# A change to a kernel

A Trainium2 kernel in Tile. Each change is traced through the code before it is run; then its result is given, and at the end why.

## The inputs

From the reference program:

~~~python
kernel_name = 'mk_sandwich_d1_jaxref_r2_320b6b'
_drawn_inputs = setup_inputs
def setup_inputs(seed: int=0):
    np.random.seed(seed)
    _w = jnp.asarray
    def _L0_attn_setup():
        import jax, jax.numpy as jnp
        import numpy as np
        D_MODEL = 512
        NUM_HEADS = 16
        HEAD_DIM = D_MODEL // NUM_HEADS
        ALPHA = 1.0
        key = jax.random.key(seed)
        ks = jax.random.split(key, 9)
        B, T, D = (2, 1024, D_MODEL)
        s = 1.0 / np.sqrt(D)
        inp = {'x': jax.random.normal(ks[0], (B, T, D), dtype=jnp.float32), 'Wq': jax.random.uniform(ks[1], (D, D), jnp.float32, -s, s), 'bq': jax.random.uniform(ks[2], (D,), jnp.float32, -s, s), 'Wk': jax.random.uniform(ks[3], (D, D), jnp.float32, -s, s), 'bk': jax.random.uniform(ks[4], (D,), jnp.float32, -s, s), 'Wv': jax.random.uniform(ks[5], (D, D), jnp.float32, -s, s), 'bv': jax.random.uniform(ks[6], (D,), jnp.float32, -s, s), 'Wo': jax.random.uniform(ks[7], (D, D), jnp.float32, -s, s), 'bo': jax.random.uniform(ks[8], (D,), jnp.float32, -s, s)}
        return inp
    _L0_attn_in = _L0_attn_setup()
    def _L0_ffn_setup():
        import jax, jax.numpy as jnp
        import numpy as np
        IN_FEATURES = 512
        ACT_BITS = 4
        def _hadamard(size: int) -> np.ndarray:
            h = np.array([[1.0]], dtype=np.float64)
            while h.shape[0] < size:
                h = np.block([[h, h], [h, -h]])
            return (h / np.sqrt(size)).astype(np.float32)
        def _quantize_activations(x, bits=ACT_BITS):
            pos = 2 ** (bits - 1) - 1
            neg = 2 ** (bits - 1)
            scale = jnp.clip(jnp.max(jnp.abs(jax.lax.stop_gradient(x)), axis=-1, keepdims=True), 1e-05) / pos
            q = jnp.clip(jnp.round(x / scale), -neg, pos) * scale
            return x + jax.lax.stop_gradient(q - x)
        def _ternary_quantize_ste(w):
            scale = jnp.clip(jnp.mean(jnp.abs(jax.lax.stop_gradient(w)), axis=1, keepdims=True), 1e-05)
            n = w / scale
            tern = jnp.where(n > 0.5, 1.0, jnp.where(n < -0.5, -1.0, 0.0))
            q = tern * scale
            return w + jax.lax.stop_gradient(q - w)
        key = jax.random.key(seed)
        k1, k2 = jax.random.split(key)
        x = jax.random.normal(k1, (8, 4096, IN_FEATURES), dtype=jnp.float32)
        bound = 1.0 / np.sqrt(IN_FEATURES)
        weight = jax.random.uniform(k2, (512, IN_FEATURES), dtype=jnp.float32, minval=-bound, maxval=bound)
        return {'x': x, 'weight': weight}
    _L0_ffn_in = _L0_ffn_setup()
    _d = {'L0_attn_x': _L0_attn_in['x'], 'L0_attn_Wq': _L0_attn_in['Wq'], 'L0_attn_bq': _L0_attn_in['bq'], 'L0_attn_Wk': _L0_attn_in['Wk'], 'L0_attn_bk': _L0_attn_in['bk'], 'L0_attn_Wv': _L0_attn_in['Wv'], 'L0_attn_bv': _L0_attn_in['bv'], 'L0_attn_Wo': _L0_attn_in['Wo'], 'L0_attn_bo': _L0_attn_in['bo'], 'L0_ffn_weight': _L0_ffn_in['weight']}
    _x0 = _d['L0_attn_x']
    _d['L0_attn_x'] = jax.random.normal(jax.random.fold_in(jax.random.key(seed), 1), (8, 1024, 512), dtype=_x0.dtype)
    del _x0
    return _d
def setup_inputs(seed=0):
    import zlib
    import numpy as np
    out = dict(_drawn_inputs(seed))
    spreads = {}
    factors = {}
    for name, (base, spread) in spreads.items():
        noise = np.random.default_rng([zlib.crc32(name.encode()), seed]).standard_normal(out[name].shape)
        drawn = base * np.exp(spread * noise) if base else spread * noise
        out[name] = jnp.asarray(drawn.astype(out[name].dtype))
    for name, factor in factors.items():
        out[name] = (out[name] * factor).astype(out[name].dtype)
    return out
~~~

## The kernel

This version passes the check below. Parts that the changes do not touch are left out, as marked.

~~~python
import math
from contextlib import ExitStack
import concourse.bass as bass
import concourse.tile as tile
from concourse import mybir
from concourse.masks import make_identity
from concourse._compat import with_exitstack
F32 = mybir.dt.float32
BF16 = mybir.dt.bfloat16
I32 = mybir.dt.int32
AF = mybir.ActivationFunctionType
ALU = mybir.AluOpType
AX = mybir.AxisListType
P = 128
B, T, D = 8, 1024, 512
H, HD = 16, 32
KD = D // P
CT = 512
NCHUNK = T // CT
TPC = CT // P
HPG = P // HD
NG = H // HPG
EPS = 1e-5
SCALE_MIN = 1e-5
QPOS = 7.0
MASKED = -3.0e38
ROUND = 12582912.0
ROOT_HD = math.sqrt(HD)
SLACK = 1.01
BAND_LIMIT = 12.5
NORM, REST = 4, 14
# ... lines 32 to 47 left out
):
    nc = tc.nc
    PSUM = bass.MemoryType.PSUM
    xf = x.rearrange("b t d -> (b t) d")
    of = out.rearrange("b t d -> (b t) d")
    const = ctx.enter_context(tc.tile_pool(name="const", bufs=1))
    ident = const.tile([P, P], F32, name="ident")
    make_identity(nc, ident)
    ident_bf = const.tile([P, P], BF16, name="ident_bf")
    nc.vector.tensor_copy(ident_bf, ident)
    neghalf = const.tile([P, TPC], F32, name="neghalf")
    nc.gpsimd.memset(neghalf, -0.5)
    round_col = const.tile([P, 1], F32, name="round_col")
    nc.gpsimd.memset(round_col, ROUND)
    half1 = const.tile([P, 1], F32, name="half1")
    nc.gpsimd.memset(half1, 0.5)
    ones = const.tile([P, P], F32, name="ones")
    nc.gpsimd.memset(ones, 1.0)
    decay_cols = const.tile([P, 2, 2], F32, name="decay_cols")
# ... lines 67 to 76 left out
    head_rows = const.tile([P, HD], BF16, name="head_rows")
# ... lines 78 to 80 left out
    bq_sb = const.tile([P, KD], F32, name="bq_sb")
    bk_sb = const.tile([P, KD], F32, name="bk_sb")
    bvT_sb = const.tile([P, KD], F32, name="bvT_sb")
    had_sb = const.tile([P, P], F32, name="had_sb")
    had0_sb = const.tile([P, P], F32, name="had0_sb")
    bqk_step = const.tile([P, 2, 2], F32, name="bqk_step")
    bo2 = const.tile([P, D], F32, name="bo2")
    allmax = const.tile([P, 1], F32, name="allmax")
    nc.gpsimd.memset(allmax, 0.0)
    ternT = const.tile([P, KD, D], BF16, name="ternT")
    wscale_row = const.tile([P, D], F32, name="wscale_row")
    def rstd_of(small, var, n, name):
        r = small.tile([P, n], F32, tag=f"rstd{n}", name=name)
        nc.gpsimd.tensor_scalar(r, var, EPS, None, ALU.add)
        nc.gpsimd.tensor_tensor(r, r, neghalf[:, :n], ALU.pow)
        return r
    def stats(small, src, name):
        st = small.tile([P, 6], F32, tag="st", name=f"st_{name}")
        mv = small.tile([P, 2], F32, tag="mv", name=f"mv_{name}")
        nc.vector.bn_stats(st, src)
        nc.vector.bn_aggr(mv, st)
        return mv
    def norm_in(pools, row0, xnT, t, name):
        xc = pools.row.tile([P, D], F32, tag="xc", name=f"xc_{name}", bufs=2)
# ... lines 105 to 108 left out
        xn = pools.row.tile([P, D], F32, tag="w", name=f"xn_{name}", bufs=1)
        nmr = pools.small.tile([P, 1], F32, tag="nmr", name=f"nmr_{name}")
# ... lines 111 to 114 left out
        pt = pools.ps_m.tile([P, KD, P], F32, tag="pm", name=f"xnT_ps_{name}")
# ... lines 116 to 119 left out
    def project(pools, name, lhs, rhs):
        ps = pools.ps_m.tile([P, D], F32, tag="pm", name=f"{name}_ps")
        for k in range(KD):
            nc.tensor.matmul(ps, lhs(k), rhs(k), start=(k == 0), stop=(k == KD - 1))
        return ps
    def project_qk(pools, which, w, bias_sb, dst, xnT, o, n):
        osl = slice(o * P, (o + 1) * P)
        ps = project(pools, f"{which}_{n}_{o}", lambda k: w[:, k, osl], lambda k: xnT[:, k, :])
        nc.scalar.activation(dst[:, o, :], ps, AF.Identity, bias=bias_sb[:, o : o + 1])
    def project_v(pools, w, v, xnT, t, n):
        tsl = slice(t * P, (t + 1) * P)
        ps = project(pools, f"v_{n}_{t}", lambda k: xnT[:, k, tsl], lambda k: w[:, k, :])
        nc.scalar.copy(v[:, t, :], ps)
    def rest(pools, n, row0, oT, warm=(0, 0, 0), last=False, made=None, homes=("wT", "qi")):
        row, small = pools.row, pools.small
        yield
        xr = row.tile([P, D], F32, tag="u3" if last else "xr", name=f"xr_{n}", bufs=1)
        nc.sync.dma_start(xr, xf[row0, :])
        if not made:
            ps = project(pools, f"o_{n}", oT, lambda k: wo_sb[:, k, :])
        yield
        if made:
            y = made()
        else:
            y = row.tile([P, D], F32, tag="y", name=f"y_{n}", bufs=2)
# ... lines 145 to 147 left out
        ca = small.tile([P, 1], F32, tag="ca", name=f"ca_{n}")
        nc.gpsimd.tensor_scalar(ca, mva[:, 0:1], ra, -1.0, ALU.mult, ALU.mult)
        yield
        x1 = row.tile([P, D], F32, tag="x1", name=f"x1_{n}", bufs=3)
        nc.vector.scalar_tensor_tensor(x1, y, ra, xr, ALU.mult, ALU.add)
        half = D // 2
        u = row.tile([P, D], F32, tag=homes[0], name=f"u_{n}", bufs=1)
# ... lines 155 to 157 left out
        w = row.tile([P, 2, 2, P], F32, tag="w", name=f"w_{n}", bufs=1)
# ... lines 159 to 161 left out
        pt = pools.ps_m.tile([P, KD, P], F32, tag="pm", name=f"wT_ps_{n}")
# ... lines 163 to 166 left out
        wT = row.tile([P, KD, P], F32, tag=homes[0], name=f"wT_{n}", bufs=1)
        nc.scalar.copy(wT, pt)
        yield
        xh = pools.ps_m.tile([P, D], F32, tag="pm", name=f"h_{n}_ps")
# ... lines 171 to 180 left out
        var = small.tile([P, 1], F32, tag="var", name=f"var_{n}")
# ... lines 182 to 184 left out
        rb = small.tile([P, 1], F32, tag="rstd1", name=f"rstd_b_{n}")
# ... lines 186 to 188 left out
        sc = small.tile([P, 1], F32, tag="sc", name=f"sc_{n}")
# ... lines 190 to 192 left out
        isc = small.tile([P, 1], F32, tag="isc", name=f"isc_{n}")
# ... lines 194 to 196 left out
        qf = row.tile([P, D], F32, tag=homes[0], name=f"qf_{n}", bufs=1)
        nc.scalar.activation(qf, xh, AF.Identity, bias=round_col, scale=isc)
        qi = row.tile([P, D], BF16, tag=homes[1], name=f"qi_{n}", bufs=1)
        nc.vector.tensor_scalar(qi, qf, ROUND, QPOS, ALU.subtract, ALU.min)
        yield
        pq = pools.ps_m.tile([P, KD, P], BF16, tag="pm", name=f"qiT_ps_{n}")
# ... lines 203 to 206 left out
        qiT = row.tile([P, KD, P], BF16, tag=homes[1], name=f"qiT_{n}", bufs=1)
# ... lines 208 to 211 left out
        y2 = row.tile(
# ... lines 213 to 218 left out
        cc = small.tile([P, 1], F32, tag="cc", name=f"cc_{n}")
        if last:
            nc.vector.tensor_scalar(mvc[:, 0:1], mvc[:, 0:1], -1.0, None, ALU.mult)
            nc.vector.scalar_tensor_tensor(cc, mvc[:, 0:1], rc, ca, ALU.mult, ALU.add)
            yield
            left, right = slice(0, half), slice(half, D)
            nc.scalar.activation(y2[:, right], y2[:, right], AF.Identity, bias=cc, scale=rc)
            nc.vector.tensor_scalar(y2[:, left], y2[:, left], rc, cc, ALU.mult, ALU.add)
            for cols in (left, right):
                nc.vector.tensor_tensor(y2[:, cols], y2[:, cols], x1[:, cols], ALU.add)
                nc.sync.dma_start(of[row0, cols], y2[:, cols])
            yield
            return
        nc.gpsimd.tensor_scalar(cc, mvc[:, 0:1], rc, -1.0, ALU.mult, ALU.mult)
        nc.gpsimd.tensor_tensor(cc, cc, ca, ALU.add)
        yield
        nc.scalar.activation(y2, y2, AF.Identity, bias=cc, scale=rc)
        nc.gpsimd.tensor_tensor(y2, y2, x1, ALU.add)
        nc.sync.dma_start(of[row0, :], y2)
        yield
    class Pools:
        pass
    class Banks:
        def __init__(self, pool):
            self.pool, self.turn, self.named = pool, 0, None
        def tile(self, shape, dtype, tag, name):
            at, self.named = self.turn if self.named is None else self.named, None
            self.turn = (at + 1) % 3
            return self.pool.tile(shape, dtype, tag=f"{tag}{at}", name=name)
    def band():
        es = ExitStack()
        pools = Pools()
        pools.row = es.enter_context(tc.tile_pool(name="row", bufs=2))
        pools.small = es.enter_context(tc.tile_pool(name="small", bufs=4))
        big = es.enter_context(tc.tile_pool(name="big", bufs=2))
        wts = es.enter_context(tc.tile_pool(name="wts", bufs=1))
        pools.ps_m = Banks(es.enter_context(tc.tile_pool(name="ps_m", bufs=1, space=PSUM)))
        ps_s = es.enter_context(tc.tile_pool(name="ps_s", bufs=1, space=PSUM))
        ps_a = es.enter_context(tc.tile_pool(name="ps_a", bufs=1, space=PSUM))
        small, row = pools.small, pools.row
        class Chunk:
            def __init__(self, at):
                self.at = at
                self.b, self.c = divmod(at, NCHUNK)
                self.n = f"{self.b}_{self.c}"
                self.made = [None, None]
        def norm_tile(ch, t):
            if t == 0:
                ch.xnT = big.tile([P, KD, CT], F32, tag="xnT", name=f"xnT_{ch.n}")
            r0 = ch.b * T + ch.c * CT + t * P
            return norm_in(pools, slice(r0, r0 + P), ch.xnT, t, f"{ch.n}_{t}")
        def norms_of(ch, which, srcs):
            ps = pools.ps_m.tile([P, CT], F32, tag="pm", name=f"n{which}_{ch.n}")
            for g, sq in enumerate(srcs):
                nc.tensor.matmul(
                    ps[g * HD : (g + 1) * HD, :], head_rows, sq, start=True, stop=True
                )
            return ps
        def largest_of(ch, which, ps):
            m = small.tile([P, 1], F32, tag=f"m{which}", name=f"m{which}_{ch.n}")
            nc.vector.tensor_reduce(m, ps, AX.X, ALU.max)
            return m
        def squares(ch, which, src):
            sq = row.tile([P, KD, CT], BF16, tag="sq", name=f"sq{which}_{ch.n}", bufs=1)
            for o in range(0, KD, 2):
                nc.scalar.activation(sq[:, o : o + 2, :], src[:, o : o + 2, :], AF.Square)
            return [sq[:, o, :] for o in range(KD)]
        HB = 2
        HW = HB * P
        class Weight:
            def __init__(self, w, name):
                self.w, self.name = w, name
                self.a11, self.a12 = w[:, :HB, :HW], w[:, HB:, :HW]
                self.a21, self.a22 = w[:, :HB, HW:], w[:, HB:, HW:]
            def combine(self):
                made = []
                for i in (1, 2, 4):
                    made.append(wts.tile([P, HB, HW], F32, name=f"{self.name}_s{i}"))
                s1, s2, s4 = made
                nc.gpsimd.tensor_tensor(s1, self.a21, self.a22, ALU.add)
                nc.gpsimd.tensor_tensor(s2, s1, self.a11, ALU.subtract)
                nc.gpsimd.tensor_tensor(s4, self.a12, s2, ALU.subtract)
                self.parts = {1: self.a11, 2: self.a12, 3: s4, 5: s1, 6: s2}
            def replace(self, engine=nc.gpsimd):
                engine.tensor_tensor(self.a21, self.a11, self.a21, ALU.subtract)
                engine.tensor_scalar(self.a22, self.a22, -1.0, None, ALU.mult)
                self.parts.update({4: self.a22, 7: self.a21})
        class Projections:
            ORDER = (1, 2, 6, 7, 5, 4, 3)
            def __init__(self, ch, before):
                self.ch, self.before, self.done, self.undrained = ch, before, 0, []
                x = ch.xnT
                self.parts = {1: x[:, :HB, :HW], 2: x[:, HB:, :HW], 3: x[:, HB:, HW:]}
                ch.qT = big.tile([P, KD, CT], F32, tag="qT", name=f"qT_{ch.n}")
                ch.kT = big.tile([P, KD, CT], F32, tag="kT", name=f"kT_{ch.n}")
                ch.v = big.tile([P, TPC, D], F32, tag="v", name=f"v_{ch.n}")
            def combine(self, which, engine=nc.gpsimd):
                x = self.ch.xnT
                b11, b12 = x[:, :HB, :HW], x[:, :HB, HW:]
                b21, b22 = x[:, HB:, :HW], x[:, HB:, HW:]
                if which == 0:
                    t = big.tile([P, KD, HB, HW], F32, tag="T", name=f"T_{self.ch.n}", bufs=1)
                    self.t = t
                    engine.tensor_tensor(t[:, 0], b12, b11, ALU.subtract)
                    engine.tensor_tensor(t[:, 1], b22, t[:, 0], ALU.subtract)
                    self.parts.update({5: t[:, 0], 6: t[:, 1]})
                elif which == 1:
                    engine.tensor_tensor(self.t[:, 2], b22, b12, ALU.subtract)
                    self.parts[7] = self.t[:, 2]
                else:
                    engine.tensor_tensor(self.t[:, 3], self.t[:, 1], b21, ALU.subtract)
                    self.parts[4] = self.t[:, 3]
            def product(self):
                kind, at = divmod(self.done, len(self.ORDER))
                self.done += 1
                which = self.ORDER[at]
                name = f"{'qkv'[kind]}{which}_{ch.n}"
                w, x = weights[kind].parts[which], self.parts[which]
                ps = pools.ps_m.tile([P, HB, HW], F32, tag="pm", name=f"{name}_ps")
                for o in range(HB):
                    osl = slice(o * P, (o + 1) * P)
                    for i in range(HB):
                        a, b = (x, w) if kind == 2 else (w, x)
                        nc.tensor.matmul(
                            ps[:, o, :], a[:, i, osl], b[:, i, :], start=(i == 0), stop=(i == HB - 1)
                        )
                self.undrained.append((kind, which, ps, name))
            def drain(self):
                ch = self.ch
                kind, which, ps, name = self.undrained.pop(0)
                dst = (ch.qT, ch.kT, ch.v)[kind]
                lo, hi = slice(0, HB), slice(HB, KD)
                left, right = slice(0, HW), slice(HW, 2 * HW)
                c11, c22 = dst[:, lo, left], dst[:, hi, right]
                c12, c21 = dst[:, lo, right], dst[:, hi, left]
                if kind == 2:
                    c12, c21 = c21, c12
                if which == 1:
                    self.u = row.tile([P, HB, HW], F32, tag="u2", name=f"u2_{name}", bufs=1)
                    if kind == 2:
                        nc.scalar.copy(self.u, ps)
                    else:
                        for o in range(HB):
                            nc.scalar.activation(
                                self.u[:, o, :],
                                ps[:, o, :],
                                AF.Identity,
                                bias=(bq_sb, bk_sb)[kind][:, o : o + 1],
                            )
                elif which == 2:
                    nc.vector.tensor_tensor(c11, ps, self.u, ALU.add)
                elif which == 6:
                    nc.vector.tensor_tensor(self.u, ps, self.u, ALU.add)
                elif which == 7:
                    self.u3 = row.tile([P, HB, HW], F32, tag="u3", name=f"u3_{name}", bufs=1)
                    if kind == 2:
                        nc.vector.tensor_tensor(self.u3, ps, self.u, ALU.add)
                    else:
                        for o in range(HB):
                            nc.vector.scalar_tensor_tensor(
                                self.u3[:, o, :],
                                ps[:, o, :],
                                bqk_step[:, kind, o : o + 1],
                                self.u[:, o, :],
                                ALU.add,
                                ALU.add,
                            )
                elif which == 5:
                    nc.vector.tensor_tensor(c22, ps, self.u3, ALU.add)
                    nc.vector.tensor_tensor(self.u, ps, self.u, ALU.add)
                elif which == 4:
                    nc.vector.tensor_tensor(c21, ps, self.u3, ALU.add)
                else:
                    nc.vector.tensor_tensor(c12, ps, self.u, ALU.add)
            def square(self):
                ch = self.ch
                self.sq = squares(ch, "k", ch.kT) if self.done >= 14 else squares(ch, "q", ch.qT)
            def bound(self):
                self.which = "q" if self.done < 14 else "k"
                self.norms = norms_of(self.ch, self.which, self.sq)
            def largest(self):
                if self.which == "q":
                    self.ch.mq = largest_of(self.ch, "q", self.norms)
                else:
                    self.ch.mk = largest_of(self.ch, "k", self.norms)
                    self.multiply()
            def multiply(self):
                ch, before = self.ch, self.before
                if ch.c:
                    mk = small.tile([P, 1], F32, tag="mkb", name=f"mkb_{ch.n}")
                    nc.vector.tensor_tensor(mk, ch.mk, before.mk, ALU.max)
                    mb = small.tile([P, 1], F32, tag="mb", name=f"mb_{ch.n}")
# ... lines 411 to 415 left out
                m2 = small.tile([P, 1], F32, tag="m2", name=f"m2_{ch.n}")
                nc.vector.tensor_tensor(m2, ch.mq, mk, ALU.mult)
                self.diag = diagonal(m2, ch.n)
            def shift(self, engine=nc.gpsimd):
                ch = self.ch
                shift = small.tile([P, 1], F32, tag="shift", name=f"shift_{ch.n}")
                nc.gpsimd.tensor_tensor(shift, spread_max(self.diag, ch.n), half1, ALU.pow)
                engine.tensor_scalar(shift, shift, -SLACK, -0.5, ALU.mult, ALU.add)
                engine.tensor_scalar(shift, shift, ROUND, None, ALU.add)
                engine.tensor_scalar(shift, shift, ROUND, None, ALU.subtract)
                ch.bias = small.tile([P, 2, 2], F32, tag="bias", name=f"bias_{ch.n}")
                engine.tensor_scalar(ch.bias, decay_cols, shift, None, ALU.add)
        class Output:
            def __init__(self, ch, half):
                x = ch.oT[half]
                self.n = f"{ch.n}_{half}"
                self.b11, self.b12 = x[:, :HB, :P], x[:, :HB, P:]
                self.b21, self.b22 = x[:, HB:, :P], x[:, HB:, P:]
                self.y = [None, None]
                ch.made[half] = self
            def combine(self, which):
                if which == 0:
                    self.t0 = row.tile([P, HB, P], F32, tag="t0", name=f"t0_{self.n}", bufs=1)
                    nc.gpsimd.tensor_tensor(self.t0, self.b12, self.b11, ALU.subtract)
                elif which == 1:
                    self.t1 = row.tile([P, HB, P], F32, tag="t1", name=f"t1_{self.n}", bufs=1)
                    nc.gpsimd.tensor_tensor(self.t1, self.b22, self.t0, ALU.subtract)
                    nc.gpsimd.tensor_tensor(self.b12, self.b22, self.b12, ALU.subtract)
                    self.parts = {
                        1: self.b11, 2: self.b21, 3: self.b22, 5: self.t0, 6: self.t1, 7: self.b12,
                    }
                else:
                    nc.vector.tensor_tensor(self.b21, self.t1, self.b21, ALU.subtract)
                    self.parts[4] = self.b21
            def products(self, *which):
                name = "_".join(map(str, which))
                ps = pools.ps_m.tile([P, 2, HW], F32, tag="pm", name=f"o{name}_{self.n}_ps")
                for at, i in enumerate(which):
                    for k in range(HB):
                        nc.tensor.matmul(
                            ps[:, at, :],
                            self.parts[i][:, k, :],
                            wo.parts[i][:, k, :],
                            start=(k == 0),
                            stop=(k == HB - 1),
                        )
                self.ps = {i: ps[:, at, :] for at, i in enumerate(which)}
            def drain(self, which):
                ps = self.ps[which]
                left, right = slice(0, HW), slice(HW, D)
                add = nc.vector.tensor_tensor
                if which in (2, 5):
                    tt = which // 5
                    self.y[tt] = row.tile(
                        [P, D], F32, tag="y", name=f"y_{self.n}_{tt}", bufs=2
                    )
                if which == 1:
                    self.u = row.tile([P, HW], F32, tag="ou", name=f"ou_{self.n}", bufs=1)
# ... lines 474 to 476 left out
                elif which == 6:
                    add(self.u, ps, self.u, ALU.add)
                    self.u3 = row.tile([P, HW], F32, tag="ou3", name=f"ou3_{self.n}", bufs=1)
# ... lines 480 to 489 left out
        def diagonal(col, n):
            diag = row.tile([P, P], F32, tag="diag", name=f"diag_{n}", bufs=1)
            nc.vector.tensor_scalar(diag, ident, col, None, ALU.mult)
            return diag
        def spread_max(diag, n):
            ps = pools.ps_m.tile([P, P], F32, tag="pm", name=f"m_ps_{n}")
            nc.tensor.matmul(ps, ones, diag, start=True, stop=True)
            m = small.tile([P, 1], F32, tag="spread", name=f"spread_{n}")
            nc.vector.tensor_reduce(m, ps, AX.X, ALU.max)
            return m
        class Unit:
            def __init__(self, ch, before, u):
                self.ch, self.before = ch, before
                self.half, self.g = divmod(u, NG)
                self.oT = ch.oT[self.half]
                self.n = f"{ch.n}_{self.half}_{self.g}"
                self.first = ch.c == 0 and self.half == 0
                self.both = None
            def keys(self, which):
                m = 2 * self.half + which
                return (self.before, TPC - 1) if m < 0 else (self.ch, m)
            PARTS = ((0, 0, 2 * P, P), (-1, 0, P, 0), (1, P, P, 3 * P))
            HALF = P // 2
            HALVES = (
                (0, 0, 0, 3), (0, 1, 1, 3), (1, 0, 2, 2), (-1, 1, 0, 2), (-1, 0, 0, 1), (1, 1, 3, 1),
            )
            def parts(self):
                return [p for p in self.PARTS if not (self.first and p[0] < 0)]
            def scores(self):
                ch, g = self.ch, self.g
                q0 = 2 * self.half * P
                hp = self.HALF
                column = {which: sc - qc for which, qc, _, sc in self.PARTS}
                for which, half, first, count in self.HALVES:
                    if self.first and which < 0:
                        continue
                    kc, at = self.keys(which)
                    k0, c0, c1 = at * P + half * hp, first * hp, (first + count) * hp
                    for hh in range(HPG):
                        hsl = slice(hh * HD, (hh + 1) * HD)
                        nc.tensor.matmul(
                            s[half * hp : (half + 1) * hp, hh, column[which] + c0 : column[which] + c1],
                            kc.kT[hsl, g, k0 : k0 + hp],
                            ch.qT[hsl, g, q0 + c0 : q0 + c1],
                            start=True,
                            stop=True,
                            skip_group_check=True,
                        )
                pr = big.tile([P, HPG, 2, 2, P], F32, tag="pr", name=f"pr_{self.n}")
                s5 = s.rearrange("p h (r o c) -> p h r o c", r=2, o=2)
                for own in range(2):
                    r0 = 1 if self.first and not own else 0
                    for h in range(2):
                        cols = slice(h * P // 2, (h + 1) * P // 2)
                        nc.scalar.activation(
                            pr[:, :, r0:, own, cols],
                            s5[:, :, r0:, own, cols],
                            AF.Exp,
                            bias=ch.bias[:, own, h : h + 1],
                        )
                self.pr = pr
            def mask(self):
                own = self.pr[:, :, :, 1, :]
                nc.gpsimd.affine_select(
                    out=own,
                    in_=own,
                    compare_op=ALU.is_ge,
                    fill=0.0,
                    base=0,
                    pattern=[[0, HPG], [0, 2], [1, P]],
                    channel_multiplier=-1,
                )
            def add_keys(self, engine=nc.gpsimd):
                self.both = big.tile([P, HPG, 2, P], F32, tag="both", name=f"both_{self.n}", bufs=1)
                pr, r0 = self.pr, 1 if self.first else 0
                engine.tensor_tensor(
                    self.both[:, :, r0:], pr[:, :, r0:, 0, :], pr[:, :, r0:, 1, :], ALU.add
                )
                if self.first:
                    nc.gpsimd.tensor_copy(self.both[:, :, 0], pr[:, :, 0, 1, :])
            def values(self):
                av = ps_a.tile([P, 2, 2 * P], F32, tag="av", name=f"av_{self.n}")
# ... lines 572 to 599 left out
            def divide(self):
                av = self.av
                nblk = 2 * P // HD
                st = row.tile([P, nblk, HD], F32, tag="st", name=f"sumT_{self.n}", bufs=1)
                nc.vector.transpose(st.rearrange("p b c -> p (b c)"), av[:, 1, :])
                rc = small.tile([P, nblk], F32, tag="rc", name=f"rc_{self.n}")
                nc.vector.reciprocal(rc, st[:, :, 0])
                rn = row.tile([P, nblk, HD], F32, tag="st", name=f"rn_{self.n}", bufs=1)
                nc.vector.transpose(rn, rc.unsqueeze(2).to_broadcast([P, nblk, HD]))
                nc.vector.tensor_tensor(
                    self.oT[:, self.g, :], av[:, 0, :], rn.rearrange("p b c -> p (b c)"), ALU.mult
                )
        s = ps_s.tile([P, HPG, 4 * P], F32, name="s")
# ... lines 613 to 615 left out
        WARM = {1: (24, 2, 6), 2: (0, 2, 6), 3: (8, 2, 4), 4: (8, 2, 0), 5: (8, 2, 0)}
        LEFT = TPC + 2
        def start_rest(ch, t):
            left = TPC * (len(chunks) - ch.at) - t
            half, tt = divmod(t, 2)
            oT = ch.oT[half]
            r0 = ch.b * T + ch.c * CT + t * P
            return rest(
                pools,
                f"{ch.n}_{t}",
                slice(r0, r0 + P),
                lambda k: oT[:, k, tt * P : (tt + 1) * P],
                WARM.get(left, (0, 0, 0)),
# ... lines 629 to 632 left out
        def bank(at):
            pools.ps_m.named = at
        x0 = big.tile([P, TPC, D], F32, tag="pr", name="x0")
# ... lines 636 to 639 left out
            next(g)
        wq_sb, wk_sb, wv_sb, wf_sb = load_weights(wts, big)
        weights = [Weight(w, n) for w, n in ((wq_sb, "wq"), (wk_sb, "wk"), (wv_sb, "wv"))]
        wo = Weight(wo_sb, "wo")
        warm = ps_a.tile([P, 2, 2 * P], F32, tag="av", name="warm")
        for i in range(16):
            nc.tensor.matmul(warm[:, 0, :P], ones, ones, start=True, stop=True)
        ch = chunks[0]
        ch.xnT = big.tile([P, KD, CT], F32, tag="xnT", name=f"xnT_{ch.n}")
        first = Projections(ch, None)
        made = []
        def made_of(t):
            mv = stats(small, x0[:, t, :], f"x0_{t}")
            made.append((mv, rstd_of(small, mv[:, 1:2], 1, f"rstd_x0_{t}")))
        def normalised(t):
            mv, r = made[t]
            xn = row.tile([P, D], F32, tag="x1", name=f"xn_{ch.n}_{t}", bufs=3)
            nc.vector.tensor_scalar(xn, x0[:, t, :], mv[:, 0:1], r, ALU.subtract, ALU.mult)
            made[t] = xn
        def transposed(t):
            pt = pools.ps_m.tile([P, KD, P], F32, tag="pm", name=f"xnT_ps_{ch.n}_{t}")
            for k in range(KD):
                nc.tensor.transpose(pt[:, k, :], made[t][:, k * P : (k + 1) * P], ident)
            nc.scalar.copy(ch.xnT[:, :, t * P : (t + 1) * P], pt)
        def squares_of(dst, blocks, cols):
            nc.scalar.activation(dst[:, blocks, cols], ch.qT[:, blocks, cols], AF.Square)
        made_of(0)
        made_of(1)
        normalised(0)
        made_of(2)
        normalised(1)
        made_of(3)
        normalised(2)
        transposed(0)
        prep = prepare(pools, wf_sb)
        def go(*which):
            for t in which:
                next(ahead_norms[t])
        for t in range(TPC):
            if t == 0:
                go(0, 1)
            elif t == 1:
                go(0, 2)
            elif t == 3:
                go(1, 3, 2)
            project_v(pools, wv_sb, ch.v, ch.xnT, t, ch.n)
            if t == 0:
                transposed(1)
                normalised(3)
                transposed(2)
                weights[1].combine()
            elif t == 1:
                transposed(3)
                prepare_q(wq_sb)
                weights[1].replace()
                nc.gpsimd.tensor_tensor(bqk_step[:, 0], bq_sb[:, HB:], bq_sb[:, :HB], ALU.subtract)
                nc.gpsimd.tensor_tensor(bqk_step[:, 1], bk_sb[:, HB:], bk_sb[:, :HB], ALU.subtract)
            elif t == 2:
                go(0)
                for kind in range(3):
                    first.combine(kind, nc.vector)
            else:
                weights[0].combine()
                weights[0].replace()
                next(prep)
        kinds = len(Projections.ORDER)
        first.done = kinds
        for i in range(kinds):
            first.product()
            first.drain()
            if i in (0, 2, 4):
                go((1, 2, 3)[i // 2])
            elif i in (1, 3):
                go((2, 3)[i // 2])
            next(prep)
        sqk = squares(ch, "k", ch.kT)
        first.done = 0
        sqq = row.tile([P, KD, CT], BF16, tag="sq", name=f"sqq_{ch.n}", bufs=1)
        for i in range(kinds):
            first.product()
            first.drain()
            if i == 1:
                ch.mk = largest_of(ch, "k", norms_of(ch, "k", sqk))
            elif i == 4:
                squares_of(sqq, slice(0, HB), slice(0, HW))
            elif i == 5:
                squares_of(sqq, slice(HB, KD), slice(0, CT))
            if i == 0:
                next(prep)
        squares_of(sqq, slice(0, HB), slice(HW, CT))
        weights[2].combine()
        weights[2].replace()
        bank(1)
        next(prep)
        bank(2)
        next(prep)
        bank(1)
        ch.mq = largest_of(ch, "q", norms_of(ch, "q", [sqq[:, o, :] for o in range(KD)]))
        first.multiply()
        bank(0)
        next(prep)
        bank(2)
        go(3)
        bank(1)
        first.shift(nc.vector)
        next(prep)
        def steps(gen, count):
            for _ in range(count):
                if gen is not None:
                    next(gen)
        def ahead(gens):
            held = None
            for g in gens:
                next(g)
                if held:
                    yield held
                held = g
            yield held
            while True:
                yield None
        norms_due = ahead(norm_tile(ch, t) for ch in chunks[2:] for t in range(TPC))
        rests_due = ahead(start_rest(ch, t) for ch in chunks for t in range(TPC))
        held, one, two = 0, 1, 2
        unit = None
        rest_a = rest_b = None
        for at, ch in enumerate(chunks[:-1]):
            before = chunks[at - 1] if ch.c else None
            nxt = chunks[at + 1]
            proj = Projections(nxt, ch if nxt.c else None)
            ch.oT = [
                big.tile([P, NG, 2 * P], F32, tag="oT", name=f"oT_{ch.n}_{half}")
                for half in range(2)
            ]
            for u in range(0, 2 * NG, 2):
                pair = u % NG == 0
                out = chunks[at - 1 if u == 0 else at].made[1 if u == 0 else 0] if pair else None
                if at == u == 0:
                    norm = next(norms_due)
                    steps(norm, 1)
                new = Unit(ch, before, u)
                new.scores()
                if at == u == 0:
                    proj.combine(0, nc.vector)
                if unit:
                    unit.values()
                    unit.divide()
                if out:
                    out.combine(1)
                unit = new
                steps(rest_a, 1)
                unit.mask()
                unit.add_keys()
                bank(one)
                proj.product()
                proj.drain()
                if u >= 4:
                    proj.square()
                if at or u:
                    norm = next(norms_due)
                    steps(norm, 1)
                bank(two)
                proj.product()
                proj.drain()
                rest_b = rest_a
                bank(held)
                steps(rest_b, 1)
                steps(norm, 1)
                if u == 0:
                    if at:
                        proj.combine(0)
                    proj.combine(1)
                rest_a = next(rests_due) if at or u >= 4 else None
                bank(one)
                if out:
                    out.products(1, 2)
                    steps(rest_a, 1)
                    out.drain(1)
                    out.drain(2)
                    bank(held)
                    steps(rest_b, 1)
                    out.combine(2)
                    steps(rest_b, 1)
                    bank(two)
                    out.products(6, 7)
                    out.drain(6)
                    out.drain(7)
                    bank(one)
                    out.products(4, 5)
                    out.drain(4)
                    steps(rest_a, 1)
                    out.drain(5)
                    bank(held)
                    steps(norm, 1)
                    bank(two)
                    out.products(3)
                    out.drain(3)
                else:
                    if not pair:
                        proj.product()
                        proj.drain()
                    steps(rest_a, 1)
                    bank(two)
                    steps(rest_b, 1)
                    if pair:
                        bank(held)
                        steps(norm, 1)
                    steps(rest_a, 1)
                new = Unit(ch, before, u + 1)
                new.scores()
                if u >= 4:
                    bank(held)
                    proj.bound()
                late = at == 0 and u < NG
                if not late:
                    unit.values()
                if u >= 4:
                    held, one, two = one, two, held
                bank(held)
                proj.product()
                if late:
                    unit.values()
                if not out:
                    steps(rest_b, 1)
                if u >= 4:
                    proj.largest()
                new.mask()
                if not pair:
                    bank(one)
                    steps(norm, 1)
                steps(rest_a, 1)
                proj.drain()
                new.add_keys()
                steps(rest_b, 1)
                if u < 6:
                    unit.divide()
                bank(two)
                if not pair:
                    proj.product()
                    proj.drain()
                if u == 6:
                    unit.divide()
                unit = new
                if u == 6:
                    bank(held)
                    steps(rest_a, 1)
                    bank(one)
                    proj.product()
                    bank(two)
                    proj.shift()
                    proj.drain()
                    bank(held)
                    proj.product()
                    proj.drain()
                    bank(two)
                    held, two = two, held
                elif pair:
                    steps(rest_a, 1)
                    bank(one)
                    proj.product()
                    proj.drain()
                    bank(two)
                    held, one, two = two, held, one
                else:
                    bank(one)
                    steps(rest_a, 1)
                    bank(held)
                    proj.product()
                    proj.drain()
                    bank(one)
                    held, one, two = one, two, held
                steps(rest_a, 1)
                steps(rest_b, 1)
                steps(rest_a, 2)
                if u == 0:
                    proj.combine(2)
                if not pair and (at, u) < (len(chunks) - 2, 6):
                    Output(ch, u // NG).combine(0)
                if at == 0 and u == 0:
                    wo.combine()
                elif at == 0 and u == 2:
                    wo.replace()
                    nc.gpsimd.tensor_tensor(bo2[:, HW:], bo2[:, HW:], bo2[:, :HW], ALU.subtract)
                elif at == len(chunks) - 2 and u == 4:
                    nc.sync.dma_start(wo_sb, woT.rearrange("(k p) d -> p k d", p=P))
                    nc.gpsimd.tensor_tensor(bo2[:, HW:], bo2[:, HW:], bo2[:, :HW], ALU.add)
        ch, before = chunks[-1], chunks[-2]
        ch.oT = [
            big.tile([P, NG, 2 * P], F32, tag="oT", name=f"oT_{ch.n}_{half}") for half in range(2)
        ]
        new = Unit(ch, before, 0)
        new.scores()
        unit.values()
        unit.divide()
        unit = new
        steps(rest_a, 1)
        new = Unit(ch, before, 1)
        new.scores()
        unit.mask()
        rest_b, rest_a = rest_a, next(rests_due)
        bank(held)
        steps(rest_b, 1)
        bank(one)
        steps(rest_a, 1)
        bank(two)
        steps(rest_b, 1)
        steps(rest_a, 1)
        unit.values()
        steps(rest_b, 1)
        new.mask()
        unit.divide()
        unit = new
        for u in range(2, 2 * NG, 2):
            late, rest_b, rest_a = rest_b, rest_a, next(rests_due)
# ... lines 953 to 958 left out
            unit.mask()
            bank(held)
            steps(rest_b, 1)
            bank(one)
# ... lines 963 to 971 left out
            steps(late, 1)
            bank(held)
            steps(rest_b, 1)
            unit.values()
# ... lines 976 to 982 left out
            elif u == 4:
                bank(held)
                okm = spread_max(diag, "all")
                nc.vector.tensor_scalar(ok, okm, (BAND_LIMIT / SLACK) ** 2, None, ALU.is_le)
# ... lines 987 to 994 left out
        for step in order.split():
            if step[1:]:
                bank((held, one, two)[int(step[1:])])
            next(tails[step[0]])
        es.close()
    def general():
        es = ExitStack()
        pools = Pools()
        pools.row = es.enter_context(tc.tile_pool(name="g_row", bufs=2))
        pools.small = es.enter_context(tc.tile_pool(name="g_small", bufs=4))
        big = es.enter_context(tc.tile_pool(name="g_big", bufs=2))
        pools.ps_m = es.enter_context(tc.tile_pool(name="g_ps_m", bufs=3, space=PSUM))
        ps_s = es.enter_context(tc.tile_pool(name="g_ps_s", bufs=2, space=PSUM))
        ps_a = es.enter_context(tc.tile_pool(name="g_ps_a", bufs=1, space=PSUM))
        small, row = pools.small, pools.row
        gw = es.enter_context(tc.tile_pool(name="g_w", bufs=1))
# ... lines 1011 to 1014 left out
        decay = big.tile([P, T], F32, name="decay", bufs=1)
# ... lines 1016 to 1031 left out
        def attention(ib, qT, kTs, vs):
            nb = ib + 1
            width = nb * P
            qsl = slice((ib % TPC) * P, (ib % TPC + 1) * P)
            sums = small.tile([P, H], F32, tag="sums", name=f"g_sums_{ib}")
            av = ps_a.tile([P, NG, P], F32, tag="av", name=f"g_av_{ib}")
            for g in range(NG):
                prs = []
                mx = small.tile([P, HPG], F32, tag="mx", name=f"g_mx_{ib}_{g}")
                for hh in range(HPG):
                    hsl = slice(hh * HD, (hh + 1) * HD)
                    s = ps_s.tile([P, T], F32, tag="s", name=f"g_s_{ib}_{g}_{hh}")
                    for c in range(ib // TPC + 1):
                        w = min(CT, width - c * CT)
                        nc.tensor.matmul(
                            s[:, c * CT : c * CT + w],
                            qT[hsl, g, qsl],
                            kTs[c][hsl, g, :w],
# ... lines 1050 to 1052 left out
                    pr = row.tile([P, T], F32, tag="pr", name=f"g_pr_{ib}_{g}_{hh}", bufs=5)
# ... lines 1054 to 1074 left out
                for jb in range(nb):
                    pt = pools.ps_m.tile([P, HPG, P], F32, tag="pm", name=f"g_pT_ps_{ib}_{g}_{jb}")
                    for hh in range(HPG):
                        nc.tensor.transpose(pt[:, hh, :], prs[hh][:, jb * P : (jb + 1) * P], ident)
                    prT = row.tile([P, HPG, P], F32, tag="prT", name=f"g_prT_{ib}_{g}_{jb}", bufs=3)
# ... lines 1080 to 1090 left out
            rsw = row.tile([P, H, HD], F32, tag="rsw", name=f"g_rsw_{ib}", bufs=1)
            nc.vector.tensor_copy(rsw, sums.unsqueeze(2).to_broadcast([P, H, HD]))
            rp = pools.ps_m.tile([P, NG, P], F32, tag="pm", name=f"g_rp_{ib}")
# ... lines 1094 to 1101 left out
            rn = row.tile([P, NG, P], F32, tag="rn", name=f"g_rn_{ib}", bufs=1)
            nc.scalar.copy(rn, rp)
            oT = row.tile([P, NG, P], F32, tag="oT", name=f"g_oT_{ib}", bufs=2)
            nc.vector.tensor_tensor(oT, av, rn, ALU.mult)
            return oT
        with tc.For_i(0, B, 1) as b:
            kTs, vs = [], []
            for c in range(NCHUNK):
                n = f"g_{c}"
                xnT = big.tile([P, KD, CT], F32, tag="xnT", name=f"xnT_{n}", bufs=1)
                for t in range(TPC):
                    row0 = bass.ds(b * T + (c * CT + t * P), P)
                    for _ in norm_in(pools, row0, xnT, t, f"{n}_{t}"):
                        pass
                qT = big.tile([P, KD, CT], F32, tag="qT", name=f"qT_{n}", bufs=1)
                kT = big.tile([P, KD, CT], F32, tag="kT", name=f"kT_{n}")
                v = big.tile([P, TPC, D], F32, tag="v", name=f"v_{n}")
# ... lines 1119 to 1133 left out
    def load_weight(w, name, dma, pool, tag=None, whole=True):
        s = pool.tile([P, KD, D], F32, name=name, **({"tag": tag} if tag else {}))
        if whole:
            dma.dma_start(s, w.rearrange("(k p) d -> p k d", p=P))
            return s
        for k in range(KD):
            dma.dma_start(s[:, k, :], w[k * P : (k + 1) * P, :])
        return s
    wo_sb = const.tile([P, KD, D], F32, name="wo_sb")
    def load_weights(wts, big):
        wv_sb = load_weight(wvT, "wv_sb", nc.scalar, wts, whole=False)
        nc.scalar.dma_start(bk_sb, bk)
        nc.scalar.dma_start(bq_sb, bq)
        wk_sb = load_weight(wkT, "wk_sb", nc.sync, wts)
        wq_sb = load_weight(wqT, "wq_sb", nc.sync, wts)
        wf_sb = load_weight(wf, "wf_sb", nc.sync, big, "pr")
        nc.sync.dma_start(wo_sb, woT.rearrange("(k p) d -> p k d", p=P))
        nc.sync.dma_start(bvT_sb, bv.rearrange("(k p) -> p k", p=P))
        nc.sync.dma_start(bo2, bo.partition_broadcast(P))
        nc.sync.dma_start(had_sb, had[0:P, 0:P])
        return wq_sb, wk_sb, wv_sb, wf_sb
    def prepare_q(wq_sb, bias=True):
        for k in range(KD):
            nc.scalar.mul(wq_sb[:, k, :], wq_sb[:, k, :], 1.0 / ROOT_HD)
        if bias:
            nc.gpsimd.tensor_scalar(bq_sb, bq_sb, 1.0 / ROOT_HD, None, ALU.mult)
    def prepare(pools, wf_sb):
        row, w = pools.row, wf_sb
        ws = const.tile([P, KD], F32, name="wscale")
        below = row.tile([P, D], F32, tag="y", name="absolute", bufs=2)
# ... lines 1164 to 1166 left out
        hi = const.tile([P, KD], F32, name="wscale_hi")
        lo = const.tile([P, KD], F32, name="wscale_lo")
        nc.vector.tensor_scalar(hi, ws, 0.5, None, ALU.mult)
        nc.vector.tensor_scalar(lo, ws, -0.5, None, ALU.mult)
        diag = row.tile([P, KD, P], F32, tag="xr", name="wdiag", bufs=1)
        belows, terns = {}, {}
        yield
        def less(k):
            below = row.tile([P, D], F32, tag="y", name=f"below_{k}", bufs=2)
            nc.vector.tensor_scalar(below, w[:, k, :], lo[:, k : k + 1], None, ALU.is_lt)
            belows[k] = below
        def ternary(k):
            tern = row.tile([P, D], BF16, tag=("qi", "st")[k % 2], name=f"tern_{k}", bufs=1)
            nc.vector.scalar_tensor_tensor(
                tern, w[:, k, :], hi[:, k : k + 1], belows[k], ALU.is_gt, ALU.subtract
            )
            nc.vector.tensor_scalar(
                diag[:, k, :], ident, ws[:, k : k + 1], 1.0 / QPOS, ALU.mult, ALU.mult
            )
            terns[k] = tern
        def transposed(k):
            pt = pools.ps_m.tile([P, KD, P], BF16, tag="pm", name=f"ternT_ps_{k}")
            for i in range(KD):
                nc.tensor.transpose(pt[:, i, :], terns[k][:, i * P : (i + 1) * P], ident_bf)
            nc.vector.tensor_copy(ternT[:, :, k * P : (k + 1) * P], pt)
# ... lines 1192 to 1206 left out
        bvw = row.tile([P, D], F32, tag="wT", name="bvw", bufs=1)
        nc.gpsimd.tensor_scalar(bvw, wo_sb[:, 0, :], bvT_sb[:, 0:1], None, ALU.mult)
        for k in range(1, KD):
            more = row.tile([P, D], F32, tag="y2", name=f"bvw_{k}", bufs=2)
# ... lines 1211 to 1217 left out
        pr = pools.ps_m.tile([P, D], F32, tag="pm", name="wscale_ps")
# ... lines 1219 to 1221 left out
        ps = pools.ps_m.tile([P, D], F32, tag="pm", name="bo2_ps")
# ... lines 1223 to 1225 left out
        pt = pools.ps_m.tile([P, 2, KD, P], BF16, tag="pm", name="ternT_ps_2")
# ... lines 1227 to 1235 left out
    ok = const.tile([P, 1], I32, name="ok")
# ... lines 1237 to 1241 left out
def _hadamard(size):
    import numpy as np
    h = np.array([[1.0]], dtype=np.float64)
    while h.shape[0] < size:
        h = np.block([[h, h], [h, -h]])
    return (h / np.sqrt(size)).astype(np.float32)
def kernel(**inputs):
# ... lines 1249 to 1267 left out
    for name, a in given.items():
        a = np.ascontiguousarray(a)
        arrays[f"in_{name}"] = a
        args.append(
            nc.dram_tensor(f"in_{name}", a.shape, mybir.dt.from_np(a.dtype), kind="ExternalInput").ap()
        )
    args.append(nc.dram_tensor("out_0", (B, T, D), F32, kind="ExternalOutput").ap())
# ... lines 1275 to 1279 left out
~~~

## The check

Each version is built for the chip and then run in the instruction-level simulator with its race detector on. The run must end, and the outputs must be finite and agree with the reference within bounds. A version can fail by a data race, a semaphore race, a deadlock, NaN or inf, wrong values, a read of memory that it has not written, or a refusal by the build. The simulator fills memory that was never written with NaN and refuses most reads of bytes that still belong to an earlier tile. Tile gives a tile its slot at its first write; tiles of one tag take their slots in the order in which the code first writes them, while other ready work may be reordered; a deadlock over slots is found when the kernel is built.

## Change 1, to the kernel above

~~~diff
--- before.py
+++ after.py
@@ -304,7 +304,7 @@
                 engine.tensor_scalar(self.a22, self.a22, -1.0, None, ALU.mult)
                 self.parts.update({4: self.a22, 7: self.a21})
         class Projections:
-            ORDER = (1, 2, 6, 7, 5, 4, 3)
+            ORDER = (1, 2, 6, 7, 5, 3, 4)
             def __init__(self, ch, before):
                 self.ch, self.before, self.done, self.undrained = ch, before, 0, []
                 x = ch.xnT
~~~

### Trace

1. The diff has one hunk: `ORDER = (1, 2, 6, 7, 5, 4, 3)` becomes `(1, 2, 6, 7, 5, 3, 4)`. It exchanges the products at positions 5 and 6 of each projection. It touches the time at which parts 3 and 4 are read, the `pm` bank each product takes, row tags `u2` and `u3`, and the write times of quadrants c12 and c21 of `qT`, `kT` and `v`. Shapes and indices are unchanged.

2. Are the moved product's operands made in time? Product 3 needs `weights[kind].parts[3]`, which is `s4` from `combine`, and x part 3, set in `__init__` as `x[:, HB:, HW:]`. For the first chunk, `weights[1].combine()` runs at t == 0 and `weights[0].combine()` at t == 3, both before the product loops. `weights[2].combine()` precedes the main loop. Product 4 moves later, so x part 4 (`t[:, 3]`) and weight part 4 (`a22`, from `replace`) are only given more time. This closes.

3. Do the running sums still hold? Position 4 (which 5) does c22 = ps + u3, then u = ps + u. Which 3 does `tensor_tensor(c12, ps, self.u, ALU.add)` and only reads u. Which 4 does `tensor_tensor(c21, ps, self.u3, ALU.add)` and only reads u3. Neither alters what the other reads, so the finished quadrants have the same values.

4. Can the one-slot tags deadlock? `u2` is next written at which 1 of the following kind. Its last reader is now position 5. `u3` is next written at which 7, position 3 of the following kind, after its last reader at position 6. All readers come before the next first write, so no cycle appears.

5. PSUM: `product` pushes to `undrained` and `drain` pops index 0, carrying `which` with the tile. The swapped shapes are both [P, 2, 256] F32, 2048 bytes, one bank. Bank turns depend on the call count, not on `which`. No new bank sharing arises.

6. Do later chunks square complete data? Products per trip are 4 for u=0, 6 for u=2, 4 for u=4 and 7 for u=6, giving 4, 10, 14, 21. `combine(2)` comes at the end of u=0 with done = 4, so part 4 exists before position 6. `proj.square()` at u=4 runs after done = 11, when q's seven are drained. At u=6 it runs after done = 15, when k's fourteen are drained. Whole-tile squares see all four quadrants.

7. First chunk, k: `first.done = kinds`, seven products and drains, then `sqk = squares(ch, "k", ch.kT)`. All quadrants are written first, so this closes.

8. First chunk, q: `first.done = 0`, so kind is 0 and c12, c21 are not exchanged. Here squares are interleaved. The trips are:
   - i=0: which 1, u.
   - i=1: which 2, c11 = `qT[:, 0:2, 0:256]`.
   - i=2: which 6.
   - i=3: which 7, u3.
   - i=4: which 5, c22 = `qT[:, 2:4, 256:512]`; then `squares_of(sqq, slice(0, HB), slice(0, HW))` reads c11, which is written.
   - i=5: now which 3, c12 = `qT[:, 0:2, 256:512]`; then `squares_of(sqq, slice(HB, KD), slice(0, CT))` reads `qT[:, 2:4, 0:512]`, which is c21 and c22.
   - i=6: now which 4, c21 = `qT[:, 2:4, 0:256]`.

   Has anything else written c21 before i=5? `ch.qT` is created in `Projections.__init__` of `first`, and `drain` is the printed writer of it; `project_v` at the start writes only `ch.v`. So the Square at i=5 reads 2 × 256 fp32 columns per partition that have no producer. In the old order which 4 stood at position 5 and supplied them.

9. Could the scheduler rescue it by running the which-4 drain first? The read is traced before that write, so it is a write-after-read edge, and the write waits for the ScalarE read. The stale read is therefore certain.

10. What do the bytes hold? This is the first `qT` tile of `big`, and tag `qT` in this pool has no earlier tile in the printed code. The slot is therefore fresh and holds the NaN fill, not another tile's data. The Square writes NaN into `sqq[:, 2:4, 0:256]`, `norms_of` multiplies it into PSUM, and `largest_of` reduces it into `ch.mq`. `multiply` is partly left out, but it passes `ch.mq` into `m2`, then `diagonal`, `spread_max` and `ch.bias` for the Exp of chunk 0. The NaN has already appeared in `sqq`, whatever the reduction does with it.

11. The final `squares_of(sqq, slice(0, HB), slice(HW, CT))` reads c12 after the loop, which is written. It does not redo blocks 2 and 3, so the bad squares stay.

12. Weighing: sums, slots, banks and later chunks hold. The one fault is certain on every schedule: the i == 5 square reads c21 one trip before its drain. It is an uninitialised read by nature. Since the slot is fresh and NaN-filled, the forecast is that NaN on the way is met first, with a reported unwritten read as the alternative label.

Verdict before the run: it produces NaN or inf (chance of passing: 3 in 100).

### Result

The version read memory that it had not written, or went out of bounds.

~~~text
RuntimeError: Attempt to read data for sbuf tensor qT_0_0_171 (id: 35) accessed memory that's partially uninitialized
~~~

## Trying a fix

Step 8 found it: the partially uninitialized sbuf tensor qT_0_0_171 (id 35) is the first chunk's `ch.qT`, squared at `i == 5` before c21 is drained. The repair must square each region after its writer; exchanging the last two squares keeps the new ORDER.

~~~diff
--- before.py
+++ after.py
@@ -724,8 +724,8 @@
                 squares_of(sqq, slice(0, HB), slice(0, HW))
             elif i == 5:
-                squares_of(sqq, slice(HB, KD), slice(0, CT))
+                squares_of(sqq, slice(0, HB), slice(HW, CT))
             if i == 0:
                 next(prep)
-        squares_of(sqq, slice(0, HB), slice(HW, CT))
+        squares_of(sqq, slice(HB, KD), slice(0, CT))
         weights[2].combine()
         weights[2].replace()
~~~

At `i == 5` the square now reads c12, just drained by product 3. After the loop the other one reads c21 and c22, drained at `i == 6` and `i == 4`. With the square at `i == 4`, all of `sqq` is still written once before `norms_of`. No tile, bank turn or arithmetic is added. The remaining risk is a fault in the main loop that this early read hid, and the printed counts there show every square after its drains. Chance of passing: 95 in 100.

The patched version passed the check.

The patched version passed the check; it was not run on a chip. The patch cures the fault: each region of `sqq` is squared once, after its drains. The changed `ORDER` is kept in full. What it gives up is an early start for c22: its square now stands after the loop, though product 5 is drained at `i == 4`. Squaring c22 as well as c12 at `i == 5`, and only c21 after the loop, would by the same reading mend it too.

## Why change 1 failed

The rule comes from the stated check, under which a version can fail by a read of memory that it has not written: here the Square's read of bytes that nothing has written is refused. Before the change, which 4 stood at position 5 and was drained just ahead of the square at that trip, so the write came first in code order and Tile made the square wait for it.

On a chip (not run), the Square would take leftover SBUF bytes into `ch.mq` and on towards the Exp bias. That is a real ordering fault, though its visible effect depends on those bytes.

The trace in hindsight. The fault was found, but the way it shows was misjudged. Step 8 decided it by listing the quadrant drained on each trip.

Step 10 is false in "The NaN has already appeared in `sqq`": the checker refused the read of `qT` itself. Step 12 is false in "NaN on the way is met first" for the same reason; the unwritten read it kept as an alternative is what was reported.

Recounted and correct: 2048 bytes per product tile, and product totals 4, 10, 14 and 21. The result confirms step 10's reading that the bytes were unwritten. Step 10 noted that `multiply` is partly left out, but the fault does not rest on it. The pass of the patched version agrees with steps 2 to 7, since it keeps the new order for every projection.

To carry over. When the order in which quadrants are produced changes, find every consumer interleaved by trip index, such as the `squares_of` call under `i == 5`, and check that each quadrant it reads has been drained by that trip. Where the checker refuses unwritten reads, expect the refusal at the read, before any NaN spreads.
